# Transformer block with attention, routed expert layers and channel attention

A Trainium2 kernel in raw Bass, and a series of changes to it. Each change is traced through the code, then its result is given.

The kernel runs in three `nc.Block` sections, each with one instruction stream per engine. The first takes groups of four token tiles: Vector and GpSimd normalise them, TensorE turns and multiplies them, ScalarE empties PSUM, and Vector and GpSimd split the queries into three bf16 parts that SP stores to DRAM. The second loops over pairs of heads, with GpSimd refilling `Vh`, SP refilling `stat` and `mov`, ScalarE taking exponentials, and the expert layers interleaved in the later pairs. The third gathers the expert rows, adds the attention output, runs the channel attention and stores the result. Semaphores with counted waits order the engines, and many buffers have two halves chosen by the parity of the group.

## The inputs

The reference program's inputs, by name, type and shape:

~~~text
L0_attn_x: float32 [2, 2048, 256]
L0_attn_Wqk_t: float32 [256, 256]
L0_attn_Wv_t: float32 [256, 256]
L0_attn_Wo_t: float32 [256, 256]
L0_attn_tau_t: float32 [16, 1, 1]
L0_attn_Wqk_c: float32 [256, 256]
L0_attn_Wv_c: float32 [256, 256]
L0_attn_Wo_c: float32 [256, 256]
L0_attn_tau_c: float32 [8, 1, 1]
L0_attn_ln1_w: float32 [256]
L0_attn_ln1_b: float32 [256]
L0_attn_ln2_w: float32 [256]
L0_attn_ln2_b: float32 [256]
L0_attn_gamma1: float32 [256]
L0_attn_gamma2: float32 [256]
L0_ffn_router_W: float32 [256, 8]
L0_ffn_router_b: float32 [8]
L0_ffn_W1: float32 [8, 256, 1024]
L0_ffn_b1: float32 [8, 1024]
L0_ffn_W2: float32 [8, 1024, 256]
L0_ffn_b2: float32 [8, 256]
~~~

## The kernel

This version passes the check below. Parts that the changes do not touch are left out, as marked.

~~~python
from contextlib import ExitStack
import numpy as np
import concourse.bass as bass
from concourse import mybir
F32 = mybir.dt.float32
BF16 = mybir.dt.bfloat16
I32 = mybir.dt.int32
U32 = mybir.dt.uint32
ALU = mybir.AluOpType
ACT = mybir.ActivationFunctionType
AX = mybir.AxisListType
P = 128
ALG_P = 10
FIN = (2, 6)
EPS = 1e-5
def at_least(eng, sem, value):
    if isinstance(value, int) and value <= 0:
        return
    eng.wait_ge(sem, value)
def apart(eng):
    eng.nop(nofuse=True)
def build(nc, x, Wqk_t, Wv_t, Wo_t, tau_t, Wqk_c, Wv_c, Wo_c, tau_c, ln1_w, ln1_b, ln2_w, ln2_b,
          gamma1, gamma2, router_W, router_b, W1, b1, W2, b2, out):
    NB, S, D = x.shape
    H = tau_t.shape[0]
    CH = tau_c.shape[0]
    DH = D // H
    CD = D // CH
    NE, _, F = W1.shape
    KC = D // P
    FC = F // P
    TOK = NB * S
    TILES = TOK // P
    TB = S // P
    GT = 4
    GROUPS = TILES // GT
    GN = GT * P
    GB = GROUPS // NB
    HC = P // DH
    SLOT_TILES = (TOK - NE) // P + NE
    VW = DH + 1
    NCHUNK = S // 512
    QK_SCALE = 1.0 / float(np.sqrt(DH))
    CQ_SCALE = 1.0 / float(np.sqrt(S))
    xt = x.rearrange("b (t p) d -> p (b t) d", p=P)
    outt = out.rearrange("b (t p) d -> p (b t) d", p=P)
    q_parts = nc.dram_tensor("q_parts", [3, NB * D, S], BF16).ap()
    w_parts = nc.dram_tensor("w_parts", [3, NB * H, S], BF16).ap()
    x_slots = nc.dram_tensor("x_slots", [SLOT_TILES * P, D], F32).ap()
    y_slots = nc.dram_tensor("y_slots", [SLOT_TILES * P, D], F32).ap()
    xn_rows = nc.dram_tensor("xn_rows", [P, TILES, D], F32).ap()
    b1_cols = nc.dram_tensor("b1_cols", [NE, P, FC], F32).ap()
    with ExitStack() as ctx:
        def sb(name, shape, dt=F32):
            return ctx.enter_context(nc.sbuf_tensor(name, shape, dt))
        def sem(name):
            return ctx.enter_context(nc.semaphore(name))
        ps = ctx.enter_context(nc.psum_tensor("ps", [P, 8, 512], F32))
        XNW = sb("XNW", [P, 3 * 2 * KC * F])
        XN = XNW[:, 0:TILES * D].rearrange("p (t d) -> p t d", t=TILES)
        XN_REST = XNW[:, TILES * D:]
        Aflat = sb("A", [P, NB * H * TB * DH])
        A = Aflat[:, :].rearrange("p (h t d) -> p h t d", h=NB * H, t=TB)
        Vflat = sb("V", [P, NB * H * TB * VW])
        V = Vflat[:, :].rearrange("p (h m d) -> p h m d", h=NB * H, m=TB)
        YG = Vflat[:, 0:TILES * D].rearrange("p (t d) -> p t d", t=TILES)
# ... lines 67 to 97 left out
        work = sb("work", [P, 16640])
        def views(area):
            at = [0]
            def take(shape, dt=F32):
                n = int(np.prod(shape))
                words = n if dt == F32 else n // 2
                v = area[:, at[0]:at[0] + words]
                at[0] += words
                assert at[0] <= area.shape[1], at[0]
                if dt != F32:
                    v = v.bitcast(dt)
                if len(shape) > 1:
                    names = "abcdef"[:len(shape)]
                    v = v.rearrange("p (" + " ".join(names) + ") -> p " + " ".join(names),
                                    **{k: s for k, s in zip(names, shape)})
                return v
            return take
        take = views(Aflat[:, :])
        xng = take([2, GT, D])
        zg = take([2, GT, D])
        xnT = take([2, KC, GN])
        aT = take([2, KC, GN])
        qp = views(XN_REST)([2, 3, KC, GN], BF16)
        take = views(work[:, :])
        stat_mov = take([2 * S])
        take_b = views(stat_mov)
        stat = take_b([2, S], BF16)
        mov = take_b([2, S], BF16)
        Vh = take([2, TB, VW])
        osb = take([2, 512])
        rec = take([2, TB])
        scale = take([2])
        big = take([2 * S])
        probs = big.rearrange("p (a b) -> p a b", a=2)
        take_b = views(big)
        qf = take_b([KC, GN])
        sq = take_b([KC, GN])
        qr = take_b([KC, GN])
        wf = take_b([GN])
        wr = take_b([GN])
        spare = take([3 * GN])
        wp = views(spare)([2, 3, GN], BF16)
# ... lines 140 to 161 left out
        const_loaded = sem("const_loaded")
        late_loaded = sem("late_loaded")
        pool_step = sem("pool_step")
        stats1_step = sem("stats1_step")
        stats2_step = sem("stats2_step")
        rest_ready = sem("rest_ready")
        q2_ready = sem("q2_ready")
        dve_route_step = sem("dve_route_step")
        act_step = sem("act_step")
        consts_made = sem("consts_made")
        zero_made = sem("zero_made")
        slots_zeroed = sem("slots_zeroed")
        var1_ready = sem("var1_ready")
        rstd1_ready = sem("rstd1_ready")
# ... lines 176 to 178 left out
        z_ready = sem("z_ready")
        xn_kept = [sem("xn_kept0"), sem("xn_kept1")]
        tr_ready = sem("tr_ready")
        tr_taken = sem("tr_taken")
        router_done = sem("router_done")
        q_ready = sem("q_ready")
        scales_made = sem("scales_made")
        q_taken = sem("q_taken")
        q_split = sem("q_split")
        v_ready = sem("v_ready")
        v_taken = sem("v_taken")
        w_ready = sem("w_ready")
        w_taken = sem("w_taken")
        w_split = sem("w_split")
        parts_stored = [sem("parts_stored0"), sem("parts_stored1")]
        b1_turned = sem("b1_turned")
# ... lines 195 to 201 left out
        ranks_ready = sem("ranks_ready")
        iota_rows = sem("iota_rows")
        rows_set = sem("rows_set")
        rows_zeroed = sem("rows_zeroed")
        stack_loaded = [sem("stack_loaded0"), sem("stack_loaded1")]
        v_copied = sem("v_copied")
        scale_set = sem("scale_set")
        STAT_PARTS = (0, 0, 0, 1, 1, 2)
        MOV_PARTS = (0, 1, 2, 0, 1, 0)
        AUX = 6 * DH
        STACK_DMAS = 14
        PART_DMAS = 5
        def fill_stack(sp, i, hh):
            r0 = i * 2 * DH + hh * DH
            for k in range(6):
                sp.dma_start(stat[k * DH:(k + 1) * DH, hh], q_parts[STAT_PARTS[k], bass.ds(r0, DH), :]
                             ).then_inc(stack_loaded[hh], 16)
                sp.dma_start(mov[k * DH:(k + 1) * DH, hh], q_parts[MOV_PARTS[k], bass.ds(r0, DH), :]
                             ).then_inc(stack_loaded[hh], 16)
            w = w_parts[:, bass.ds(i * 2 + hh, 1), :].rearrange("c h n -> (c h) n")
            sp.dma_start(stat[AUX + 3:AUX + 6, hh], w).then_inc(stack_loaded[hh], 16)
            sp.dma_start(mov[AUX:AUX + 3, hh], w).then_inc(stack_loaded[hh], 16)
        def fill_v(i, hh):
            nc.gpsimd.tensor_copy(scale[:, hh:hh + 1], tau_e[:, bass.ds(2 * i + hh, 1)]).then_inc(scale_set, 1)
            nc.gpsimd.tensor_copy(Vh[:, hh], V[:, bass.ds(2 * i + hh, 1)].rearrange("p h m d -> p (h m) d")
                                  ).then_inc(v_copied, 1)
        N_CONST = 8 + NB + CH
        with nc.Block() as block:
            @block.sync
            def _(sp):
                def load_x(G, par):
                    at_least(sp, xn_ready, G - 1)
                    sp.dma_start(xg[:, par], xt[:, bass.ds(G * GT, GT), :]).then_inc(xload[par], 16)
                def keep(G, par):
                    sp.wait_ge(xn_ready, G + 1)
                    sp.dma_start(XN[:, bass.ds(G * GT, GT), :], xng[:, par]).then_inc(xn_kept[par], 16)
                    sp.dma_start(xn_rows[:, bass.ds(G * GT, GT), :], xng[:, par]).then_inc(xn_kept[par], 16)
                def store_parts(G, par):
                    b, tok = G // GB, (G % GB) * GN
                    sp.wait_ge(q_split, G + 1)
                    for part in range(3):
                        sp.dma_start(q_parts[part, bass.ds(b * D, D), bass.ds(tok, GN)]
                                     .rearrange("(c p) n -> p c n", p=P), qp[:, par, part]).then_inc(parts_stored[par], 16)
                    sp.wait_ge(w_split, G + 1)
                    for c in range(KC):
                        sp.dma_start(w_parts[:, bass.ds(b * H + c * HC, HC), bass.ds(tok, GN)].rearrange("c h n -> h c n"),
                                     wp[32 * c:32 * c + HC, par]).then_inc(parts_stored[par], 16)
                load_x(0, 0)
                load_x(1, 1)
                def const(dst, src):
                    sp.dma_start(dst, src).then_inc(const_loaded, 16)
# ... lines 253 to 265 left out
                for dst, src in ((wo, Wo_t), (wqkc, Wqk_c), (wvc, Wv_c), (woc, Wo_c)):
                    sp.dma_start(dst[:, :, :], src.rearrange("(c p) n -> p c n", p=P)).then_inc(late_loaded, 16)
                for dst, src in ((l2w, ln2_w), (l2b, ln2_b), (g1r, gamma1), (g2r, gamma2)):
                    sp.dma_start(dst[:, :], src.partition_broadcast(P)).then_inc(late_loaded, 16)
                sp.dma_start(b1row[0:NE * FC], b1.rearrange("e (c p) -> (e c) p", p=P)).then_inc(late_loaded, 16)
                sp.wait_ge(zero_made, 1)
                for k in range(SLOT_TILES):
                    sp.dma_start(x_slots[k * P:(k + 1) * P, :], zero).then_inc(slots_zeroed, 16)
                for G in (0, 1):
                    keep(G, G)
# ... lines 276 to 278 left out
                with sp.Fori(1, GROUPS // 2 - 1) as it:
                    for par in range(2):
                        G = 2 * it + par
# ... lines 282 to 285 left out
                sp.wait_ge(parts_stored[1], PART_DMAS * 16 * 2)
                sp.wait_ge(rows_set, 1)
                fill_stack(sp, 0, 0)
                for G in (GROUPS - 2, GROUPS - 1):
# ... lines 290 to 294 left out
                sp.dma_start(b1_cols.rearrange("e p c -> p e c"),
                             b1T.rearrange("p (e c) -> p e c", e=NE)).then_inc(b1_stored, 16)
                for par in range(2):
                    sp.wait_ge(parts_stored[par], PART_DMAS * 16 * GROUPS // 2)
                    sp.wait_ge(xn_kept[par], 32 * GROUPS // 2)
                sp.wait_ge(b1_stored, 16)
                sp.wait_ge(slots_zeroed, 16 * SLOT_TILES)
            @block.gpsimd
            def _(pool):
                nc.gpsimd.memset(nhalf[:, :], -0.5)
                nc.gpsimd.memset(zero, 0.0).then_inc(zero_made, 1)
                nc.gpsimd.memset(ident[:, :], 0.0)
                nc.gpsimd.memset(ones[:, :], 1.0)
                nc.gpsimd.memset(tri, 1.0)
                nc.gpsimd.memset(sel[:, 0:HC], -0.5)
                nc.gpsimd.memset(sel[:, HC:], 0.0)
                nc.gpsimd.memset(blockones[:, :], 1.0)
                nc.gpsimd.memset(V[:, :, :, DH:VW], 1.0)
                nc.gpsimd.iota(io_i[0:1], pattern=[[1, SLOT_TILES]], base=0, channel_multiplier=0).then_inc(pool_step, 1)
                pool.wait_ge(pool_step, 1)
                nc.gpsimd.affine_select(out=ident[:, :], in_=ident[:, :], compare_op=ALU.not_equal, fill=1.0,
                                        base=0, pattern=[[-1, P]], channel_multiplier=1)
                nc.gpsimd.affine_select(out=tri, in_=tri, compare_op=ALU.is_gt, fill=0.0,
                                        base=0, pattern=[[1, P]], channel_multiplier=-1)
                nc.gpsimd.affine_select(out=sel[:, 0:HC], in_=sel[:, 0:HC], compare_op=ALU.is_ge, fill=0.0,
                                        base=0, pattern=[[-DH, HC]], channel_multiplier=1)
                nc.gpsimd.affine_select(out=blockones[:, :].rearrange("p (a b) -> p a b", b=CD),
                                        in_=blockones[:, :].rearrange("p (a b) -> p a b", b=CD),
                                        compare_op=ALU.is_ge, fill=0.0, base=0, pattern=[[-CD, P // CD], [0, CD]],
                                        channel_multiplier=1).then_inc(pool_step, 1)
                pool.wait_ge(pool_step, 2)
                nc.gpsimd.affine_select(out=sel[:, 0:HC], in_=sel[:, 0:HC], compare_op=ALU.is_ge, fill=0.0,
                                        base=DH - 1, pattern=[[DH, HC]], channel_multiplier=-1)
# ... lines 328 to 332 left out
                nc.gpsimd.iota(io_ei, pattern=[[1, NE]], base=0, channel_multiplier=0).then_inc(pool_step, 1)
                pool.wait_ge(pool_step, 3)
                nc.gpsimd.tensor_copy(io_e, io_ei).then_inc(iota_rows, 1)
                def rstd1(G, par):
                    pool.wait_ge(var1_ready, G + 1)
                    nc.gpsimd.tensor_tensor(rs1[:, par], ve1[:, par], nhalf[:, :], ALU.pow).then_inc(rstd1_ready, 1)
                def rstd2(G, par):
                    pool.wait_ge(var2_ready, G + 1)
                    nc.gpsimd.tensor_tensor(rs2[:, par], ve2[:, par], nhalf[:, :], ALU.pow).then_inc(rstd2_ready, 1)
                def back(G, par):
                    def step(n):
                        pool.wait_ge(pool_step, 3 + 2 * G + n)
                    rows = slice(0, 64)
                    w = wp[rows, par]
                    pool.wait_ge(w_taken, G + 1)
                    nc.gpsimd.tensor_tensor(wr[rows], wf[rows], w[:, 0], ALU.subtract).then_inc(pool_step, 1)
                    step(1)
                    apart(pool)
                    nc.gpsimd.tensor_copy(w[:, 1], wr[rows]).then_inc(pool_step, 1)
                    pool.wait_ge(q2_ready, G + 1)
                    nc.gpsimd.tensor_tensor(qp[:, par, 2], qr, qp[:, par, 1], ALU.subtract).then_inc(q_split, 1)
                    step(2)
                    nc.gpsimd.tensor_tensor(w[:, 2], wr[rows], w[:, 1], ALU.subtract).then_inc(w_split, 1)
                def group(G, par, first=False, last=False):
                    rstd2(G, par)
                    if not last:
                        rstd1(G + 1, 1 - par)
                    if not first:
                        back(G - 1, 1 - par)
                rstd1(0, 0)
                group(0, 0, first=True)
                group(1, 1)
                with pool.Fori(1, GROUPS // 2 - 1) as it:
                    for par in range(2):
                        group(2 * it + par, par)
                pool.wait_ge(scales_made, 1)
                pool.wait_ge(v_taken, 2 * GB)
                fill_v(0, 0)
                group(GROUPS - 2, 0)
                fill_v(0, 1)
                group(GROUPS - 1, 1, last=True)
                back(GROUPS - 1, 1)
            @block.vector
            def _(dve):
                def stats_x(G, par):
                    def step(n):
                        dve.wait_ge(stats1_step, G * 2 + n)
                        apart(dve)
                    dve.wait_ge(xload[par], 16 * (G // 2) + 16)
                    apart(dve)
                    for t in range(GT):
                        last = nc.vector.bn_stats(st1[:, par, t], xg[:, par, t])
                    last.then_inc(stats1_step, 1)
                    step(1)
                    for t in range(GT):
                        last = nc.vector.bn_aggr(mv1[:, par, t], st1[:, par, t])
                    last.then_inc(stats1_step, 1)
                    step(2)
                    nc.vector.tensor_scalar(ve1[:, par], mv1[:, par, :, 1], EPS, None, ALU.add).then_inc(var1_ready, 1)
                def make_xn(G, par):
                    def step(n):
# ... lines 394 to 411 left out
                    step(2)
                    nc.vector.tensor_scalar(ve2[:, par], mv2[:, par, :, 1], EPS, None, ALU.add).then_inc(var2_ready, 1)
                def make_z(G, par):
                    dve.wait_ge(rstd2_ready, G + 1)
                    for t in range(GT):
                        last = nc.vector.tensor_scalar(zg[:, par, t], xng[:, par, t], mv2[:, par, t, 0:1],
                                                       rs2[:, par, t:t + 1], ALU.subtract, ALU.mult)
                    last.then_inc(z_ready, 1)
                def back(G, par):
                    dve.wait_ge(q_taken, 2 * G + 2)
                    at_least(dve, q_split, G)
                    nc.vector.tensor_tensor(qr, qf, qp[:, par, 0], ALU.subtract).then_inc(rest_ready, 1)
                    dve.wait_ge(rest_ready, G + 1)
                    nc.vector.tensor_copy(qp[:, par, 1], qr).then_inc(q2_ready, 1)
                def group(G, par, first=False, last=False):
                    make_xn(G, par)
                    if not last:
                        stats_x(G + 1, 1 - par)
                    make_z(G, par)
                    if not first:
                        back(G - 1, 1 - par)
                words = stat_mov[AUX:P]
                nc.vector.memset(words, 0.0).then_inc(rows_zeroed, 1)
                stats_x(0, 0)
                group(0, 0, first=True)
                dve.wait_ge(rows_zeroed, 1)
                pair = float(np.array([0x3F803F80], np.uint32).view(np.float32)[0])
                nc.vector.memset(stat_mov[AUX:AUX + 6], pair).then_inc(rows_set, 1)
                dve.wait_ge(const_loaded, 16 * N_CONST)
                nc.vector.tensor_scalar(tau_e[:, :], tau_e[:, :], 2.0 * QK_SCALE, None, ALU.mult)
                nc.vector.tensor_scalar(tauc[:, :], tauc[:, :], CQ_SCALE, None, ALU.mult).then_inc(scales_made, 1)
                group(1, 1)
                with dve.Fori(1, GROUPS // 2 - 1) as it:
                    for par in range(2):
                        group(2 * it + par, par)
                group(GROUPS - 2, 0)
                group(GROUPS - 1, 1, last=True)
                dve.wait_ge(router_done, GROUPS)
                nc.vector.tensor_tensor(lg, ps[:, 2, 0:TILES * NE].rearrange("p (t e) -> p t e", e=NE),
                                        rb.unsqueeze(1).broadcast_to([P, TILES, NE]), ALU.add).then_inc(lg_ready, 1)
                back(GROUPS - 1, 1)
            @block.scalar
            def _(act):
                def group(G, par):
                    for k in range(4):
                        act.wait_ge(tr_ready, 4 * G + k + 1)
                        if k == 0:
                            at_least(act, router_done, G - 1)
                        if k == 2:
                            at_least(act, v_ready, 2 * (G - 1))
                        if k < 2:
                            nc.scalar.copy(xnT[:, par, k], ps[:, k]).then_inc(tr_taken, 1)
                        else:
                            nc.scalar.activation(aT[:, par, k - 2], ps[:, k - 2], ACT.Identity,
                                                 bias=l1b[:, k - 2:k - 1], scale=l1w[:, k - 2:k - 1]).then_inc(tr_taken, 1)
                    at_least(act, parts_stored[par], PART_DMAS * 16 * (G // 2))
                    for M in range(KC):
                        act.wait_ge(q_ready, 2 * G + M + 1)
                        if M == 0:
                            at_least(act, rest_ready, G)
                            at_least(act, w_ready, G)
                        nc.scalar.copy(qp[:, par, 0, M], ps[:, 3 + M])
                        nc.scalar.activation(sq[:, M], ps[:, 3 + M], ACT.Square)
                        nc.scalar.copy(qf[:, M], ps[:, 3 + M]).then_inc(q_taken, 1)
                    b, m0 = G // GB, (G % GB) * GT
                    for k in range(2):
                        act.wait_ge(v_ready, 2 * G + k + 1)
                        nc.scalar.copy(
                            V[:, bass.ds(b * H, H), bass.ds(m0 + 2 * k, 2), 0:DH].rearrange("p h m d -> p m h d"),
                            ps[:, 5 + k].rearrange("p (m h d) -> p m h d", m=2, h=H)).then_inc(v_taken, 1)
                    act.wait_ge(w_ready, G + 1)
                    at_least(act, w_split, G)
                    nc.scalar.copy(wp[0:64, par, 0], ps[0:64, 7])
                    nc.scalar.copy(wf[0:64], ps[0:64, 7]).then_inc(w_taken, 1)
                act.wait_ge(const_loaded, 16 * N_CONST)
                group(0, 0)
                group(1, 1)
                with act.Fori(1, GROUPS // 2) as it:
                    for par in range(2):
                        group(2 * it + par, par)
                act.wait_ge(b1_turned, 1)
                nc.scalar.copy(b1T, ps[:, 0, 0:NE * FC]).then_inc(b1_copied, 1)
                nc.scalar.copy(wvcT[:, :, :], ps[:, 1].rearrange("p (a b) -> p a b", a=KC))
            @block.tensor
            def _(pe):
# ... lines 497 to 537 left out
                pe.wait_ge(consts_made, 1)
                pe.wait_ge(const_loaded, 16 * N_CONST)
                for G in (0, 1):
                    turn(G, G)
                    products(G, G)
                with pe.Fori(1, GROUPS // 2) as it:
                    for par in range(2):
                        turn(2 * it + par, par)
                        products(2 * it + par, par)
                pe.wait_ge(late_loaded, 16 * 9)
                pe.wait_ge(tr_taken, 4 * GROUPS)
                nc.tensor.transpose(ps[:, 0, 0:NE * FC], b1row[0:NE * FC], ident[0:NE * FC, 0:NE * FC])
# ... lines 550 to 564 left out
        PAIRS = NB * H // 2
        STEPS = 2 * TB
        FIRST = PAIRS - SLOT_TILES // 3
        assert SLOT_TILES == 3 * (PAIRS - FIRST)
        SUBS = 10
        TILE_DMAS = 5
        AV, Y, RING = 4, 5, 6
# ... lines 572 to 617 left out
        with nc.Block() as block:
            @block.sync
            def _(sp):
                def load_stack(i, hh):
                    at_least(sp, logits_ready, 2 * (STEPS * (i - 1) + TB * (hh + 1)))
                    fill_stack(sp, i, hh)
                def load_tile(i, tt):
                    n = 3 * (i - FIRST) + tt
                    at_least(sp, y_taken, n - 2)
                    e = sp.value_load(emap[0:1, bass.ds(n, 1)], min_val=0, max_val=NE - 1)
                    def get(dst, src):
                        sp.dma_start(dst, src).then_inc(tile_loaded[tt], 16)
                    get(xs[:, tt], x_slots[bass.ds(n * P, P), :])
                    get(w1s[:, tt], W1[bass.ds(e, 1)].rearrange("e (c p) f -> p (e c) f", p=P))
                    get(b1s[:, tt], b1_cols[bass.ds(e, 1)].rearrange("e p c -> (e p) c"))
                    get(w2s[:, tt], W2[bass.ds(e, 1)].rearrange("e (c p) n -> p (e c) n", p=P))
                    get(b2s[:, tt], b2[bass.ds(e, 1), :].broadcast_to([P, D]))
                for i in range(FIRST - 1):
                    load_stack(i + 1, 0)
                    load_stack(i + 1, 1)
                sp.wait_ge(routed, 1)
                sp.wait_ge(scattered, 16 * TILES)
                for tt in range(3):
                    load_tile(FIRST, tt)
                load_stack(FIRST, 0)
                load_stack(FIRST, 1)
                def ahead(i):
                    load_tile(i + 1, 0)
                    load_stack(i + 1, 0)
                    load_tile(i + 1, 1)
                    load_tile(i + 1, 2)
                    load_stack(i + 1, 1)
                with sp.Fori(FIRST, PAIRS - 1) as i:
                    ahead(i)
            @block.gpsimd
            def _(pool):
                def copy_v(i, hh):
                    at_least(pool, av_done, STEPS * (i - 1) + TB * (hh + 1))
                    apart(pool)
                    fill_v(i, hh)
                def store_y(i, tt):
                    n = 3 * (i - FIRST) + tt
                    pool.wait_ge(y_taken, n + 1)
                    pool.dma_start(y_slots[bass.ds(n * P, P), :], ysb[:, tt]).then_inc(y_stored[tt], 16)
                pool.wait_ge(routed, 1)
                for t in range(TILES):
                    if t == TILES // 2:
                        copy_v(1, 0)
                    nc.gpsimd.indirect_dma_start(x_slots, bass.IndirectOffsetOnAxis(ap=pos_u[:, t:t + 1], axis=0),
                                                 XN[:, t], None).then_inc(scattered, 16)
                copy_v(1, 1)
                for i in range(2, FIRST + 1):
                    copy_v(i, 0)
                    copy_v(i, 1)
                with pool.Fori(FIRST, PAIRS - 1) as i:
                    store_y(i, 0)
                    copy_v(i + 1, 0)
                    store_y(i, 1)
                    store_y(i, 2)
                    copy_v(i + 1, 1)
                for tt in range(3):
                    store_y(PAIRS - 1, tt)
                for tt in range(3):
                    pool.wait_ge(y_stored[tt], 16 * (PAIRS - FIRST))
            @block.scalar
            def _(act):
                def body(i, route=False):
                    for s in range(STEPS):
                        g = STEPS * i + s
                        if route and s == 2:
                            act.wait_ge(logits_shifted, 1)
                            nc.scalar.activation(ex, lg, ACT.Exp).then_inc(logits_exp, 1)
                        if s % TB == 0:
                            act.wait_ge(scale_set, 2 * i + s // TB + 1)
                        for half in range(2):
                            act.wait_ge(logits_ready, 2 * g + half + 1)
                            if half == 0:
                                at_least(act, av_done, g - 1)
                            nc.scalar.activation(probs[:, s % 2, half * 1024:(half + 1) * 1024],
                                                 ps[:, 2 * half:2 * half + 2].rearrange("p a b -> p (a b)"),
                                                 ACT.Exp, scale=scale[:, s // TB:s // TB + 1]
                                                 ).then_inc(probs_ready, 1)
                body(0, route=True)
                with act.Fori(1, PAIRS) as i:
                    body(i)
            @block.vector
            def _(dve):
                nc.vector.memset(ps[:, AV], 0.0).then_inc(o_cleared, 1)
                def take_o(i, hh):
                    head = 2 * i + hh
                    dve.wait_ge(av_done, TB * (head + 1))
                    nc.vector.tensor_copy(osb[:, hh], ps[:, AV]).then_inc(o_copied, 1)
                def norm(i, experts, use, hh, shift):
# ... lines 711 to 721 left out
                def body(i, experts):
                    uses = plan(i, experts)
                    use = use_numbers(uses)
                    for s in range(STEPS):
                        if s == 0 and not (isinstance(i, int) and i == 0):
                            take_o(i - 1, 1)
                        if s == TB:
                            take_o(i, 0)
                        for u in uses[s]:
                            kind, a, b = u
                            k = use[u]
                            if kind == "o":
                                norm(i, experts, use, a, b)
                                continue
                            dve.wait_ge(ring_ready, ring_base(i, experts) + k + 1)
                            if kind == "x":
                                nc.vector.tensor_copy(xsT[:, a, b], ps[:, bank(i, k), 0:P]).then_inc(ring_taken, 1)
                            else:
                                nc.vector.tensor_scalar(hT[:, b], ps[:, bank(i, k), 0:P], b1s[:, a, b:b + 1], 0.0,
                                                        ALU.add, ALU.max).then_inc(ring_taken, 1)
                        if experts and s < 3 * SUBS and s % SUBS == SUBS - 1:
                            tt = s // SUBS
                            dve.wait_ge(y_ready, 3 * (i - FIRST) + tt + 1)
                            at_least(dve, y_stored[tt], 16 * (i - FIRST))
                            nc.vector.tensor_tensor(ysb[:, tt], ps[:, Y, 0:D], b2s[:, tt], ALU.add).then_inc(y_taken, 1)
                n = [0]
                def mark(ins):
                    n[0] += 1
                    ins.then_inc(dve_route_step, 1)
                    dve.wait_ge(dve_route_step, n[0])
                def over_experts(v):
                    return v.unsqueeze(2).broadcast_to([P, TILES, NE])
                def over_tiles(v):
                    return v.unsqueeze(1).broadcast_to([P, TILES, NE])
                mx, sm, pm, idx = (s32[:, k] for k in range(4))
                dve.wait_ge(late_loaded, 16 * 9)
                mark(nc.vector.tensor_tensor(wo[:, :, :], wo[:, :, :],
                                             g1r[:, :].unsqueeze(1).broadcast_to([P, KC, D]), ALU.mult))
                mark(nc.vector.tensor_reduce(diag[:, :], ident[:, :].rearrange("p (a b) -> p b a", b=CD), AX.X, ALU.add))
                dve.wait_ge(lg_ready, 1)
                mark(nc.vector.tensor_reduce(mx, lg, AX.X, ALU.max))
                nc.vector.tensor_tensor(lg, lg, over_experts(mx), ALU.subtract).then_inc(logits_shifted, 1)
                dve.wait_ge(logits_exp, 1)
                mark(nc.vector.tensor_reduce(sm, ex, AX.X, ALU.add))
                mark(nc.vector.reciprocal(sm, sm))
                mark(nc.vector.tensor_tensor(ex, ex, over_experts(sm), ALU.mult))
                mark(nc.vector.tensor_reduce(gate[:, :], ex, AX.X, ALU.max))
                mark(nc.vector.tensor_tensor(lg, ex, over_experts(gate[:, :]), ALU.is_equal))
                dve.wait_ge(consts_made, 1)
# ... lines 771 to 791 left out
                mark(nc.vector.tensor_tensor(cum, cum, mask, ALU.mult))
                mark(nc.vector.tensor_reduce(mx, cum, AX.X, ALU.add))
                ends = s8[0:1, 3].unsqueeze(1).broadcast_to([1, SLOT_TILES, NE])
                mark(nc.vector.tensor_tensor(ek[0:1], io_k[0:1].unsqueeze(2).broadcast_to([1, SLOT_TILES, NE]), ends,
                                             ALU.is_ge))
                mark(nc.vector.tensor_reduce(ek1[0:1], ek[0:1], AX.X, ALU.add))
                mark(nc.vector.tensor_scalar(ek1[0:1], ek1[0:1], float(NE - 1), None, ALU.min))
                mark(nc.vector.tensor_copy(emap[:, :], ek1[0:1]))
                nc.vector.tensor_copy(pos_u[:, :], mx).then_inc(routed, 1)
                body(0, False)
                with dve.Fori(1, FIRST) as i:
                    body(i, False)
                body(FIRST, True)
                with dve.Fori(FIRST + 1, PAIRS) as i:
                    body(i, True)
                take_o(PAIRS - 1, 1)
                norm(PAIRS, True, {("o", 1, -1): 0}, 1, -1)
            @block.tensor
            def _(pe):
# ... lines 811 to 840 left out
                def body(i, experts, last_one=False, route=False):
                    uses = plan(i, experts)
                    use = use_numbers(uses)
                    for s in range(STEPS):
                        if s + 1 < STEPS:
                            logits(i, s + 1)
                        elif not last_one:
                            logits(i + 1, 0)
                        if route and s == 10:
                            pe.wait_ge(mask_ready, 1)
                            picks, n = mask.rearrange("p t e -> p (t e)"), TILES * NE
                            nc.tensor.matmul(ps[:, Y, 0:n], tri, picks, start=True, stop=True)
                            nc.tensor.matmul(ps[:, Y, n:2 * n], ones[:, :], picks, start=True, stop=True
                                             ).then_inc(ranks_ready, 1)
                        sub, tt = s % SUBS, s // SUBS
                        for u in uses[s]:
                            kind, a, b = u
                            k = use[u]
                            at_least(pe, ring_taken, ring_base(i, experts) + k - 1)
                            if kind == "o":
                                turn_o(i, k, a, b)
                            elif kind == "x":
                                if b == 0:
                                    pe.wait_ge(tile_loaded[a], 16 * TILE_DMAS * (i - FIRST + 1))
                                nc.tensor.transpose(ps[:, bank(i, k), 0:P], xs[:, a, b * P:(b + 1) * P],
                                                    ident[:, :]).then_inc(ring_ready, 1)
                            else:
                                if b == 0:
                                    pe.wait_ge(ring_taken, ring_base(i, experts) + use[("x", a, 1)] + 1)
                                for c in range(KC):
                                    last = nc.tensor.matmul(ps[:, bank(i, k), 0:P], w1s[:, a, c, b * P:(b + 1) * P],
                                                            xsT[:, a, c], start=(c == 0), stop=(c == KC - 1))
                                last.then_inc(ring_ready, 1)
                        if experts and tt < 3 and sub >= 2:
                            c = sub - 2
                            pe.wait_ge(ring_taken, ring_base(i, experts) + use[("h", tt, c)] + 1)
                            if c == 0:
                                at_least(pe, y_taken, 3 * (i - FIRST) + tt)
                            ins = nc.tensor.matmul(ps[:, Y, 0:D], hT[:, c], w2s[:, tt, c],
                                                   start=(c == 0), stop=(c == FC - 1))
                            if c == FC - 1:
                                ins.then_inc(y_ready, 1)
                        values(i, s)
# ... lines 884 to 896 left out
        AT = take([2, KC, GN])
# ... lines 898 to 911 left out
        def use_a(G):
            return 0 if isinstance(G, int) and G == 0 else 4 * G - 2
        def use_a2(G):
            return 4 * G + 2 if isinstance(G, int) and G == GROUPS - 1 else 4 * G + 4
# ... lines 916 to 939 left out
        with nc.Block() as block:
            @block.sync
            def _(sp):
                def load(G, par):
                    at_least(sp, sum_ready, G - 1)
                    sp.dma_start(xg[:, par], xt[:, bass.ds(G * GT, GT), :]).then_inc(x_again[par], 16)
                def store(G, par):
                    sp.wait_ge(sum_ready, G + 1)
                    sp.dma_start(outt[:, bass.ds(G * GT, GT), :], og[:, par]).then_inc(out_stored[par], 16)
                for b in range(NB):
                    sp.dma_start(XN[:, b * TB:(b + 1) * TB], xn_rows[:, b * TB:(b + 1) * TB]).then_inc(xn_back[b], 16)
                load(0, 0)
                load(1, 1)
                with sp.Fori(0, GROUPS // 2 - 1) as it:
                    for par in range(2):
                        G = 2 * it + par
                        store(G, par)
                        load(G + 2, par)
                store(GROUPS - 2, 0)
                store(GROUPS - 1, 1)
                for par in range(2):
                    sp.wait_ge(out_stored[par], 16 * GROUPS // 2)
            @block.gpsimd
            def _(pool):
                def rstd(G, par):
                    pool.wait_ge(var3_ready, G + 1)
                    nc.gpsimd.tensor_tensor(rs1[:, par], ve1[:, par], nhalf[:, :], ALU.pow).then_inc(rstd3_ready, 1)
                for G in range(GROUPS):
                    rstd(G, G % 2)
                    for t in range(G * GT, (G + 1) * GT):
                        nc.gpsimd.indirect_dma_start(YG[:, t], None, y_slots,
                                                     bass.IndirectOffsetOnAxis(ap=pos_u[:, t:t + 1], axis=0)
                                                     ).then_inc(gathered, 16)
            @block.scalar
            def _(act):
# ... lines 975 to 1010 left out
                act.wait_ge(alg_exp, 1)
                nc.scalar.activation(ll, ll, ACT.Exp).then_inc(gram_copied, 1)
                act.wait_ge(alg_pe, 4)
                nc.scalar.copy(rr.rearrange("p b c n -> p b (c n)"), ps[:, 6:8]).then_inc(gram_copied, 1)
# ... lines 1015 to 1023 left out
            def _(dve):
                nc.vector.memset(pblk, 0.0)
                nc.vector.memset(ps[:, 4:6], 0.0).then_inc(gram_cleared, 1)
                def normed(G, par):
# ... lines 1028 to 1030 left out
                    for k in range(2):
                        dve.wait_ge(wo_ready, 2 * G + k + 1)
                        xv = XN[:, bass.ds(G * GT + 2 * k, 2)]
                        nc.vector.tensor_tensor(xv, ps[:, 2 + k].rearrange("p (t d) -> p t d", t=2), xv,
                                                ALU.add).then_inc(x1_ready, 1)
                    dve.wait_ge(x1_ready, 2 * G + 2)
                    apart(dve)
# ... lines 1038 to 1044 left out
                    step(2)
                    nc.vector.tensor_scalar(ve1[:, par], mv1[:, par, :, 1], EPS, None, ALU.add).then_inc(var3_ready, 1)
                    dve.wait_ge(rstd3_ready, G + 1)
                    at_least(dve, gram_done, G - 1)
# ... lines 1049 to 1055 left out
                    nc.vector.tensor_tensor(a2g[:, par], a2g[:, par], l2w[:, :].unsqueeze(1).broadcast_to(rows),
                                            ALU.mult).then_inc(c_step, 1)
                    step(4)
                    nc.vector.tensor_tensor(a2g[:, par], a2g[:, par], l2b[:, :].unsqueeze(1).broadcast_to(rows),
                                            ALU.add).then_inc(a2_ready, 1)
                for b in range(NB):
                    dve.wait_ge(xn_back[b], 16)
# ... lines 1063 to 1067 left out
                BK = NB * KC
                n = [0]
                def mark(ins):
                    n[0] += 1
                    ins.then_inc(alg_dve, 1)
                    dve.wait_ge(alg_dve, n[0])
                def wide(v):
                    return v.unsqueeze(2).broadcast_to([P, BK, CD])
# ... lines 1076 to 1091 left out
                mark(nc.vector.tensor_reduce(c4[:, 1], ll, AX.X, ALU.max))
                nc.vector.tensor_tensor(ll, ll, wide(c4[:, 1]), ALU.subtract).then_inc(alg_exp, 1)
                dve.wait_ge(gram_copied, 3)
                mark(nc.vector.tensor_reduce(c4[:, 2], ll, AX.X, ALU.add))
# ... lines 1096 to 1101 left out
                PB = n[0]
# ... lines 1103 to 1107 left out
                def final(G, par):
                    def step(k):
                        dve.wait_ge(f_step, G + k)
# ... lines 1111 to 1118 left out
                    dve.wait_ge(fin_taken, 2 * G + 2)
                    nc.vector.tensor_tensor(og[:, par], og[:, par], xg[:, par], ALU.add).then_inc(f_step, 1)
                    step(1)
                    for t in range(GT):
# ... lines 1123 to 1228 left out
_INS = {"x": "L0_attn_x", "Wqk_t": "L0_attn_Wqk_t", "Wv_t": "L0_attn_Wv_t", "Wo_t": "L0_attn_Wo_t",
# ... lines 1230 to 1234 left out
def kernel(**inputs):
# ... lines 1236 to 1241 left out
    for short, name in _INS.items():
        a = _np.ascontiguousarray(inputs[name])
        arrays[f"in_{name}_dram"] = a
        args[short] = nc.dram_tensor(f"in_{name}_dram", a.shape, _mybir.dt.from_np(a.dtype), kind="ExternalInput").ap()
    args["out"] = nc.dram_tensor("out_0_dram", inputs["L0_attn_x"].shape, _mybir.dt.float32, kind="ExternalOutput").ap()
# ... lines 1247 to 1250 left out
~~~

## The check

Each version is built for the chip and then run in the instruction-level simulator with its race detector on. The run must end, and the outputs must be finite and agree with the reference within bounds. A version can fail by a data race (a PSUM bank conflict among them), a semaphore race, a deadlock, NaN or inf, wrong values, a read of memory that it has not written, or a refusal by the build. The simulator fills memory that was never written with NaN and refuses most reads of bytes that still belong to an earlier tile.

## Change 1, to the kernel above

~~~diff
--- before.py
+++ after.py
@@ -166,6 +166,7 @@
         stats2_step = sem("stats2_step")
         rest_ready = sem("rest_ready")
         q2_ready = sem("q2_ready")
+        last_w_step = sem("last_w_step")
         dve_route_step = sem("dve_route_step")
         act_step = sem("act_step")
         consts_made = sem("consts_made")
@@ -225,7 +226,8 @@
             nc.gpsimd.tensor_copy(scale[:, hh:hh + 1], tau_e[:, bass.ds(2 * i + hh, 1)]).then_inc(scale_set, 1)
             nc.gpsimd.tensor_copy(Vh[:, hh], V[:, bass.ds(2 * i + hh, 1)].rearrange("p h m d -> p (h m) d")
                                   ).then_inc(v_copied, 1)
-        N_CONST = 8 + NB + CH
+        N_CONST = 8 + NB
+        N_LATE = 7 + CH
         with nc.Block() as block:
             @block.sync
             def _(sp):
~~~

The change lowers `N_CONST` by `CH`, defines `N_LATE` as `7 + CH`, and adds a semaphore `last_w_step`. Two things are to be checked: whether `const_loaded` at `16 * N_CONST` means that every constant read behind that wait, `tauc` included, has landed, and whether the waits for `16 * 9` on `late_loaded` match the loads that increment it.

The kernel above runs to its end with `N_CONST = 8 + NB + CH`, so at least that many loads of 16 raise `const_loaded`. `const` issues each as `sp.dma_start(dst, src).then_inc(const_loaded, 16)` and holds no wait. The diff lowers the number awaited and moves no load.

`act.wait_ge(const_loaded, 16 * N_CONST)` now asks for 8 + NB loads while at least CH more raise the same semaphore. The Trainium skill's DMA page says a transfer's engines, up to sixteen, finish independently, that completion is not in issue order, and that a later transfer's counts can fill an earlier one's place on a shared semaphore. Different sets of loads therefore meet this wait: a semaphore race. ScalarE can go on to `l1b` and `l1w`, and Vector to `tauc` behind the same number, with loads still out.

The printed loads on `late_loaded` are four, four and one. Nine agrees with both waits for `16 * 9`, and `N_LATE` enters neither, so that place holds. The break is at `const_loaded`.

Verdict: it fails with a semaphore race.

Result: the version failed with a semaphore race.

~~~text
SemaphoreRace: Activation (I-815) waits for semaphore $102 const_loaded >= 160, which can be met by SP (I-54) (incremented it to 16), SP (I-55) (incremented it to 32), SP (I-56) (incremented it to 48), SP (I-57) (incremented it to 64), SP (I-58) (incremented it to 80), SP (I-59) (incremented it to 96), SP (I-60) (incremented it to 112), SP (I-61) (incremented it to 128), SP (I-62) (incremented it to 144), SP (I-63) (incremented it to 160) and also by SP (I-60) (incremented it to 112), SP (I-61) (incremented it to 128), SP (I-62) (incremented it to 144), SP (I-63) (incremented it to 160), SP (I-64) (incremented it to 176), SP (I-65) (incremented it to 192), SP (I-66) (incremented it to 208), SP (I-67) (incremented it to 224), SP (I-68) (incremented it to 240), SP (I-69) (incremented it to 256): on hardware the wait may pass after either.
~~~

## Change 2, to the kernel above

~~~diff
--- before.py
+++ after.py
@@ -687,15 +687,13 @@
                         if route and s == 2:
                             act.wait_ge(logits_shifted, 1)
                             nc.scalar.activation(ex, lg, ACT.Exp).then_inc(logits_exp, 1)
-                        if s % TB == 0:
-                            act.wait_ge(scale_set, 2 * i + s // TB + 1)
                         for half in range(2):
                             act.wait_ge(logits_ready, 2 * g + half + 1)
                             if half == 0:
                                 at_least(act, av_done, g - 1)
                             nc.scalar.activation(probs[:, s % 2, half * 1024:(half + 1) * 1024],
                                                  ps[:, 2 * half:2 * half + 2].rearrange("p a b -> p (a b)"),
-                                                 ACT.Exp, scale=scale[:, s // TB:s // TB + 1]
+                                                 ACT.Exp, scale=tau_e[:, bass.ds(2 * i + s // TB, 1)]
                                                  ).then_inc(probs_ready, 1)
                 body(0, route=True)
                 with act.Fori(1, PAIRS) as i:
~~~

The change makes the `Exp` activations take their scale from a column of `tau_e` instead of `scale`, and drops ScalarE's wait on `scale_set`. Two things are to be checked: whether Vector's scaling of `tau_e` is complete before any of these activations reads it, and whether column `2 * i + s // TB` is the one that `fill_v` copied for the same step.

Vector's `nc.vector.tensor_scalar(tau_e[:, :], tau_e[:, :], 2.0 * QK_SCALE, None, ALU.mult)` stands ahead of Vector's `group(1, 1)`. That group calls `back(G - 1, 1 - par)` with G = 1, which raises `rest_ready` to 1. In the same first block, ScalarE's own `group(1, 1)` runs `at_least(act, rest_ready, G)` with G = 1. VectorE's queue is strict FIFO and other Vector operations lie between, so that count means the scaling has finished. Every `Exp` with the new operand comes later in ScalarE's stream, so it reads the scaled `tau_e`.

Two halves of 1024 columns fill a row of `probs`, so S = 2048, TB = 16 and STEPS = 32. `s // TB` is 0 for steps 0 to 15 and 1 for steps 16 to 31. `fill_v(i, hh)` copies column `2 * i + hh` into `scale[:, hh:hh + 1]`, and the activation read `scale` at hh = `s // TB`. The new operand is that same column: 0 and 1 for pair 0, 2 and 3 for pair 1.

GpSimd's copies only read `tau_e`, and these two readers of it need no order. Both places hold.

Verdict: it passes the check.

Result: the version passed the check.

## Change 3, to the kernel above

~~~diff
--- before.py
+++ after.py
@@ -166,6 +166,7 @@
         stats2_step = sem("stats2_step")
         rest_ready = sem("rest_ready")
         q2_ready = sem("q2_ready")
+        last_w_step = sem("last_w_step")
         dve_route_step = sem("dve_route_step")
         act_step = sem("act_step")
         consts_made = sem("consts_made")
@@ -225,7 +226,8 @@
             nc.gpsimd.tensor_copy(scale[:, hh:hh + 1], tau_e[:, bass.ds(2 * i + hh, 1)]).then_inc(scale_set, 1)
             nc.gpsimd.tensor_copy(Vh[:, hh], V[:, bass.ds(2 * i + hh, 1)].rearrange("p h m d -> p (h m) d")
                                   ).then_inc(v_copied, 1)
-        N_CONST = 8 + NB + CH
+        N_CONST = 8 + NB
+        N_LATE = 7 + CH
         with nc.Block() as block:
             @block.sync
             def _(sp):
@@ -371,7 +373,6 @@
                 group(GROUPS - 2, 0)
                 fill_v(0, 1)
                 group(GROUPS - 1, 1, last=True)
-                back(GROUPS - 1, 1)
             @block.vector
             def _(dve):
                 def stats_x(G, par):
@@ -423,6 +424,8 @@
                     nc.vector.tensor_tensor(qr, qf, qp[:, par, 0], ALU.subtract).then_inc(rest_ready, 1)
                     dve.wait_ge(rest_ready, G + 1)
                     nc.vector.tensor_copy(qp[:, par, 1], qr).then_inc(q2_ready, 1)
+                    dve.wait_ge(q2_ready, G + 1)
+                    nc.vector.tensor_tensor(qp[:, par, 2], qr, qp[:, par, 1], ALU.subtract).then_inc(q_split, 1)
                 def group(G, par, first=False, last=False):
                     make_xn(G, par)
                     if not last:
@@ -438,8 +441,7 @@
                 pair = float(np.array([0x3F803F80], np.uint32).view(np.float32)[0])
                 nc.vector.memset(stat_mov[AUX:AUX + 6], pair).then_inc(rows_set, 1)
                 dve.wait_ge(const_loaded, 16 * N_CONST)
-                nc.vector.tensor_scalar(tau_e[:, :], tau_e[:, :], 2.0 * QK_SCALE, None, ALU.mult)
-                nc.vector.tensor_scalar(tauc[:, :], tauc[:, :], CQ_SCALE, None, ALU.mult).then_inc(scales_made, 1)
+                nc.vector.tensor_scalar(tau_e[:, :], tau_e[:, :], 2.0 * QK_SCALE, None, ALU.mult).then_inc(scales_made, 1)
                 group(1, 1)
                 with dve.Fori(1, GROUPS // 2 - 1) as it:
                     for par in range(2):
@@ -450,6 +452,14 @@
                 nc.vector.tensor_tensor(lg, ps[:, 2, 0:TILES * NE].rearrange("p (t e) -> p t e", e=NE),
                                         rb.unsqueeze(1).broadcast_to([P, TILES, NE]), ALU.add).then_inc(lg_ready, 1)
                 back(GROUPS - 1, 1)
+                rows, w = slice(0, 64), wp[0:64, 1]
+                dve.wait_ge(w_taken, GROUPS)
+                dve.wait_ge(w_split, GROUPS - 1)
+                nc.vector.tensor_tensor(wr[rows], wf[rows], w[:, 0], ALU.subtract).then_inc(last_w_step, 1)
+                dve.wait_ge(last_w_step, 1)
+                nc.vector.tensor_copy(w[:, 1], wr[rows]).then_inc(last_w_step, 1)
+                dve.wait_ge(last_w_step, 2)
+                nc.vector.tensor_tensor(w[:, 2], wr[rows], w[:, 1], ALU.subtract).then_inc(w_split, 1)
             @block.scalar
             def _(act):
                 def group(G, par):
@@ -636,6 +646,7 @@
                     load_stack(i + 1, 0)
                     load_stack(i + 1, 1)
                 sp.wait_ge(routed, 1)
+                sp.wait_ge(b1_stored, 16)
                 sp.wait_ge(scattered, 16 * TILES)
                 for tt in range(3):
                     load_tile(FIRST, tt)
@@ -660,6 +671,9 @@
                     pool.wait_ge(y_taken, n + 1)
                     pool.dma_start(y_slots[bass.ds(n * P, P), :], ysb[:, tt]).then_inc(y_stored[tt], 16)
                 pool.wait_ge(routed, 1)
+                pool.wait_ge(slots_zeroed, 16)
+                for par in range(2):
+                    pool.wait_ge(xn_kept[par], 32 * GROUPS // 2)
                 for t in range(TILES):
                     if t == TILES // 2:
                         copy_v(1, 0)
@@ -754,10 +768,6 @@
                 def over_tiles(v):
                     return v.unsqueeze(1).broadcast_to([P, TILES, NE])
                 mx, sm, pm, idx = (s32[:, k] for k in range(4))
-                dve.wait_ge(late_loaded, 16 * 9)
-                mark(nc.vector.tensor_tensor(wo[:, :, :], wo[:, :, :],
-                                             g1r[:, :].unsqueeze(1).broadcast_to([P, KC, D]), ALU.mult))
-                mark(nc.vector.tensor_reduce(diag[:, :], ident[:, :].rearrange("p (a b) -> p b a", b=CD), AX.X, ALU.add))
                 dve.wait_ge(lg_ready, 1)
                 mark(nc.vector.tensor_reduce(mx, lg, AX.X, ALU.max))
                 nc.vector.tensor_tensor(lg, lg, over_experts(mx), ALU.subtract).then_inc(logits_shifted, 1)
@@ -798,6 +808,11 @@
                 mark(nc.vector.tensor_scalar(ek1[0:1], ek1[0:1], float(NE - 1), None, ALU.min))
                 mark(nc.vector.tensor_copy(emap[:, :], ek1[0:1]))
                 nc.vector.tensor_copy(pos_u[:, :], mx).then_inc(routed, 1)
+                dve.wait_ge(late_loaded, 16 * N_LATE)
+                mark(nc.vector.tensor_tensor(wo[:, :, :], wo[:, :, :],
+                                             g1r[:, :].unsqueeze(1).broadcast_to([P, KC, D]), ALU.mult))
+                mark(nc.vector.tensor_scalar(tauc[:, :], tauc[:, :], CQ_SCALE, None, ALU.mult))
+                mark(nc.vector.tensor_reduce(diag[:, :], ident[:, :].rearrange("p (a b) -> p b a", b=CD), AX.X, ALU.add))
                 body(0, False)
                 with dve.Fori(1, FIRST) as i:
                     body(i, False)
~~~

The change adds the third `qp` part and the last group's `w` split to Vector, drops GpSimd's final `back`, and moves the `wo`, `tauc` and `diag` work after routing with new load counts. Two things are to be checked: whether `qp[:, par, 2]` has one writer and `q_split` one increment per group, and whether the loads on `late_loaded` reach `16 * N_LATE`.

Vector's `back` now writes `qp[:, par, 2]` and increments `q_split` for every group. GpSimd's `back` keeps its own such subtract and increment, and `group` still calls it for groups 0 to GROUPS - 2. Those groups have two writers and two increments, which is a fault.

The printed loads on `late_loaded` are four, four and one. `dve.wait_ge(late_loaded, 16 * N_LATE)` asks for 7 + CH, which nine loads meet only if CH is at most 2.

An earlier line breaks first. The kernel above runs to its end awaiting 8 + NB + CH loads on `const_loaded`, and no load moves, so at least CH more loads raise it than `act.wait_ge(const_loaded, 16 * N_CONST)` now awaits. The engines of each load finish independently, so different sets of loads meet the wait: a semaphore race, with constants such as `l1w` read behind it. That wait precedes ScalarE's `group(0, 0)`, whose `q_taken` increments Vector's `back` awaits, so it is met before the double write and the second block's `late_loaded` wait.

Verdict: it fails with a semaphore race.

Result: the version failed with a semaphore race.

~~~text
SemaphoreRace: Activation (I-824) waits for semaphore $102 const_loaded >= 160, which can be met by SP (I-54) (incremented it to 16), SP (I-55) (incremented it to 32), SP (I-56) (incremented it to 48), SP (I-57) (incremented it to 64), SP (I-58) (incremented it to 80), SP (I-59) (incremented it to 96), SP (I-60) (incremented it to 112), SP (I-61) (incremented it to 128), SP (I-62) (incremented it to 144), SP (I-63) (incremented it to 160) and also by SP (I-60) (incremented it to 112), SP (I-61) (incremented it to 128), SP (I-62) (incremented it to 144), SP (I-63) (incremented it to 160), SP (I-64) (incremented it to 176), SP (I-65) (incremented it to 192), SP (I-66) (incremented it to 208), SP (I-67) (incremented it to 224), SP (I-68) (incremented it to 240), SP (I-69) (incremented it to 256): on hardware the wait may pass after either.
~~~
